# Reordered interleaving of attention, projection and LayerNorm steps in the shared step schedule

A Trainium2 kernel in raw Bass, reviewed for correctness before it was run.

## The reference

~~~python
import numpy as np
import jax
import jax.numpy as jnp
def _softmax(x, axis=-1):
    return jax.nn.softmax(x, axis=axis)
def _gelu(x):
    return jax.nn.gelu(x, approximate=True)
def _silu(x):
    return jax.nn.silu(x)
def _sigmoid(x):
    return jax.nn.sigmoid(x)
def _layernorm(x, axis=-1, eps=1e-05):
    m = jnp.mean(x, axis=axis, keepdims=True)
    v = jnp.var(x, axis=axis, keepdims=True)
    return (x - m) / jnp.sqrt(v + eps)
def _scatter_add(tgt, idx, src, axis=0):
    return tgt.at[idx].add(src)
def _segment_sum(src, seg, n):
    return jax.ops.segment_sum(src, seg, n)
kernel_name = 'mk_xattn_seq_d2_seqx_r4_293345'
def setup_inputs(seed: int=0):
    np.random.seed(seed)
    _w = jnp.asarray
    def _rec_inputs():
        import jax
        import jax.numpy as jnp
        _rk = jax.random.key(seed)
        x = -0.0002928 + 1 * jax.random.normal(jax.random.fold_in(_rk, 1), (16, 256, 256), jnp.float32)
        _lenS = 256 - jax.random.randint(jax.random.fold_in(_rk, 7), (16,), 0, max(1, 256 // 4) + 1, jnp.int32)
        _lenS2 = 256 - jax.random.randint(jax.random.fold_in(_rk, 8), (16,), 0, max(1, 256 // 4) + 1, jnp.int32)
        _ctx_1024P = jax.random.normal(jax.random.fold_in(_rk, 11), (16, 16, 256), jnp.float32)
        _ctx_1024c = jax.random.dirichlet(jax.random.fold_in(_rk, 511), 0.3 * jnp.ones((16,), jnp.float32), (16, 256))
        _ctx_1024t = jnp.einsum('bsk,bkd->bsd', _ctx_1024c, _ctx_1024P)
        _ctx_1024t = _ctx_1024t * jax.lax.rsqrt(jnp.mean(jnp.square(_ctx_1024t)) + 1e-12) * 0.953939
        ctx_1024 = -1.39393e-06 + 0.999914 * (_ctx_1024t + 0.3 * jax.random.normal(jax.random.fold_in(_rk, 611), (16, 256, 256), jnp.float32))
        _validS = jnp.arange(256)[None, :] < _lenS[:, None]
        _validS2 = jnp.arange(256)[None, :] < _lenS2[:, None]
        _causal = jnp.tril(jnp.ones((256, 256), dtype=bool))
        mask_BxSxS2_bf0 = jnp.logical_not(jnp.ones((16, 256, 256), dtype=bool))
        mask_SxS_ik1 = jnp.where(jnp.broadcast_to(_validS[0:1, :], (256, 256)), 1, 0).astype(jnp.int32)
        return (x, ctx_1024, mask_BxSxS2_bf0, mask_SxS_ik1)
    x, ctx_1024, mask_BxSxS2_bf0, mask_SxS_ik1 = _rec_inputs()
    def _L0_xattn_setup():
        import jax, jax.numpy as jnp
        import numpy as np
        B, S, D_MODEL, H, DH = (2, 512, 256, 16, 64)
        LN_EPS = 1e-05
        key = jax.random.key(seed)
        ks = jax.random.split(key, 12)
        sc_in = 1.0 / np.sqrt(D_MODEL)
        sc_hd = 1.0 / np.sqrt(H * DH)
        return {'Q': jax.random.normal(ks[0], (B, S, D_MODEL), jnp.float32), 'K': jax.random.normal(ks[1], (B, S, D_MODEL), jnp.float32), 'V': jax.random.normal(ks[2], (B, S, D_MODEL), jnp.float32), 'attn_mask': jnp.zeros((B, S, S), dtype=bool), 'Wq': jax.random.normal(ks[3], (D_MODEL, H * DH), jnp.float32) * sc_in, 'bq': jax.random.normal(ks[4], (H * DH,), jnp.float32) * 0.01, 'Wk': jax.random.normal(ks[5], (D_MODEL, H * DH), jnp.float32) * sc_in, 'bk': jax.random.normal(ks[6], (H * DH,), jnp.float32) * 0.01, 'Wv': jax.random.normal(ks[7], (D_MODEL, H * DH), jnp.float32) * sc_in, 'bv': jax.random.normal(ks[8], (H * DH,), jnp.float32) * 0.01, 'Wo': jax.random.normal(ks[9], (H * DH, D_MODEL), jnp.float32) * sc_hd, 'bo': jax.random.normal(ks[10], (D_MODEL,), jnp.float32) * 0.01, 'gamma': jnp.ones((D_MODEL,), jnp.float32), 'beta': jnp.zeros((D_MODEL,), jnp.float32)}
    _L0_xattn_all = _L0_xattn_setup()
    _L0_xattn_in = {k: v for k, v in _L0_xattn_all.items() if k in ('Wq', 'bq', 'Wk', 'bk', 'Wv', 'bv', 'Wo', 'bo', 'gamma', 'beta')}
    del _L0_xattn_all
    def _L1_xattn_setup():
        import jax, jax.numpy as jnp
        import numpy as np
        D_MODEL = 256
        N_HEAD = 16
        D_FF = 1024
        EPS = 1e-05
        def _linear(x, w, b):
            return jnp.einsum('bli,io->blo', x, w) + b
        def _layernorm(x, g, b):
            mu = jnp.mean(x, -1, keepdims=True)
            var = jnp.mean(jnp.square(x - mu), -1, keepdims=True)
            return (x - mu) * jax.lax.rsqrt(var + EPS) * g + b
        def _attention(q, k, v, mask):
            B, Lq, D = q.shape
            H = N_HEAD
            hd = D // H
            qh = q.reshape(B, Lq, H, hd)
            kh = k.reshape(B, k.shape[1], H, hd)
            vh = v.reshape(B, v.shape[1], H, hd)
            scores = jnp.einsum('bqhd,bkhd->bhqk', qh, kh) / jnp.sqrt(jnp.float32(hd)).astype(q.dtype)
            if mask is not None:
                scores = jnp.where(mask[None, None] != 0, jnp.finfo(scores.dtype).min, scores)
            p = jax.nn.softmax(scores, axis=-1)
            out = jnp.einsum('bhqk,bkhd->bqhd', p, vh).reshape(B, Lq, D)
            return out
        key = jax.random.key(seed)
        ks = jax.random.split(key, 32)
        B, L, S, D, F = (2, 512, 512, D_MODEL, D_FF)
        std = 0.02
        inp = {'tgt': jax.random.normal(ks[0], (B, L, D), jnp.float32), 'memory': jax.random.normal(ks[1], (B, S, D), jnp.float32), 'tgt_mask': jnp.triu(jnp.ones((L, L), jnp.int32), k=1)}
        names = ['q', 'k', 'v', 'o', 'cq', 'ck', 'cv', 'co']
        for i, n in enumerate(names):
            inp[n + '_w'] = jax.random.normal(ks[2 + i], (D, D), jnp.float32) * std
            inp[n + '_b'] = jnp.zeros((D,), jnp.float32)
        inp['lin1_w'] = jax.random.normal(ks[12], (D, F), jnp.float32) * std
        inp['lin1_b'] = jnp.zeros((F,), jnp.float32)
        inp['lin2_w'] = jax.random.normal(ks[13], (F, D), jnp.float32) * std
        inp['lin2_b'] = jnp.zeros((D,), jnp.float32)
        for i, n in enumerate(['ln1', 'ln2', 'ln3']):
            inp[n + '_g'] = jnp.ones((D,), jnp.float32)
            inp[n + '_b'] = jnp.zeros((D,), jnp.float32)
        return inp
    _L1_xattn_all = _L1_xattn_setup()
    _L1_xattn_in = {k: v for k, v in _L1_xattn_all.items() if k in ('q_w', 'q_b', 'k_w', 'k_b', 'v_w', 'v_b', 'o_w', 'o_b', 'cq_w', 'cq_b', 'ck_w', 'ck_b', 'cv_w', 'cv_b', 'co_w', 'co_b', 'lin1_w', 'lin1_b', 'lin2_w', 'lin2_b', 'ln1_g', 'ln1_b', 'ln2_g', 'ln2_b', 'ln3_g', 'ln3_b')}
    del _L1_xattn_all
    return {'x': x, 'ctx_1024': ctx_1024, 'mask_BxSxS2_bf0': mask_BxSxS2_bf0, 'mask_SxS_ik1': mask_SxS_ik1, 'L0_xattn_Wq': _L0_xattn_in['Wq'], 'L0_xattn_bq': _L0_xattn_in['bq'], 'L0_xattn_Wk': _L0_xattn_in['Wk'], 'L0_xattn_bk': _L0_xattn_in['bk'], 'L0_xattn_Wv': _L0_xattn_in['Wv'], 'L0_xattn_bv': _L0_xattn_in['bv'], 'L0_xattn_Wo': _L0_xattn_in['Wo'], 'L0_xattn_bo': _L0_xattn_in['bo'], 'L0_xattn_gamma': _L0_xattn_in['gamma'], 'L0_xattn_beta': _L0_xattn_in['beta'], 'L1_xattn_q_w': _L1_xattn_in['q_w'], 'L1_xattn_q_b': _L1_xattn_in['q_b'], 'L1_xattn_k_w': _L1_xattn_in['k_w'], 'L1_xattn_k_b': _L1_xattn_in['k_b'], 'L1_xattn_v_w': _L1_xattn_in['v_w'], 'L1_xattn_v_b': _L1_xattn_in['v_b'], 'L1_xattn_o_w': _L1_xattn_in['o_w'], 'L1_xattn_o_b': _L1_xattn_in['o_b'], 'L1_xattn_cq_w': _L1_xattn_in['cq_w'], 'L1_xattn_cq_b': _L1_xattn_in['cq_b'], 'L1_xattn_ck_w': _L1_xattn_in['ck_w'], 'L1_xattn_ck_b': _L1_xattn_in['ck_b'], 'L1_xattn_cv_w': _L1_xattn_in['cv_w'], 'L1_xattn_cv_b': _L1_xattn_in['cv_b'], 'L1_xattn_co_w': _L1_xattn_in['co_w'], 'L1_xattn_co_b': _L1_xattn_in['co_b'], 'L1_xattn_lin1_w': _L1_xattn_in['lin1_w'], 'L1_xattn_lin1_b': _L1_xattn_in['lin1_b'], 'L1_xattn_lin2_w': _L1_xattn_in['lin2_w'], 'L1_xattn_lin2_b': _L1_xattn_in['lin2_b'], 'L1_xattn_ln1_g': _L1_xattn_in['ln1_g'], 'L1_xattn_ln1_b': _L1_xattn_in['ln1_b'], 'L1_xattn_ln2_g': _L1_xattn_in['ln2_g'], 'L1_xattn_ln2_b': _L1_xattn_in['ln2_b'], 'L1_xattn_ln3_g': _L1_xattn_in['ln3_g'], 'L1_xattn_ln3_b': _L1_xattn_in['ln3_b']}
def reference(x, ctx_1024, mask_BxSxS2_bf0, mask_SxS_ik1, L0_xattn_Wq, L0_xattn_bq, L0_xattn_Wk, L0_xattn_bk, L0_xattn_Wv, L0_xattn_bv, L0_xattn_Wo, L0_xattn_bo, L0_xattn_gamma, L0_xattn_beta, L1_xattn_q_w, L1_xattn_q_b, L1_xattn_k_w, L1_xattn_k_b, L1_xattn_v_w, L1_xattn_v_b, L1_xattn_o_w, L1_xattn_o_b, L1_xattn_cq_w, L1_xattn_cq_b, L1_xattn_ck_w, L1_xattn_ck_b, L1_xattn_cv_w, L1_xattn_cv_b, L1_xattn_co_w, L1_xattn_co_b, L1_xattn_lin1_w, L1_xattn_lin1_b, L1_xattn_lin2_w, L1_xattn_lin2_b, L1_xattn_ln1_g, L1_xattn_ln1_b, L1_xattn_ln2_g, L1_xattn_ln2_b, L1_xattn_ln3_g, L1_xattn_ln3_b):
    import jax
    import jax.numpy as jnp
    def _L0_xattn_ref(Q, K, V, attn_mask, Wq, bq, Wk, bk, Wv, bv, Wo, bo, gamma, beta):
        import jax, jax.numpy as jnp
        import numpy as np
        B, S, D_MODEL, H, DH = (2, 512, 256, 16, 64)
        LN_EPS = 1e-05
        b, s, _ = Q.shape
        q = (Q @ Wq + bq).reshape(b, s, H, DH).transpose(0, 2, 1, 3)
        k = (K @ Wk + bk).reshape(b, s, H, DH).transpose(0, 2, 1, 3)
        v = (V @ Wv + bv).reshape(b, s, H, DH).transpose(0, 2, 1, 3)
        scale = 1.0 / jnp.sqrt(jnp.asarray(DH, q.dtype))
        scores = jnp.einsum('bhqd,bhkd->bhqk', q, k) * scale
        scores = jnp.where(attn_mask[:, None, :, :], jnp.asarray(-1000000000.0, scores.dtype), scores)
        attn = jax.nn.softmax(scores, axis=-1)
        ctx = jnp.einsum('bhqk,bhkd->bhqd', attn, v)
        ctx = ctx.transpose(0, 2, 1, 3).reshape(b, s, H * DH)
        out = ctx @ Wo + bo + Q
        mu = jnp.mean(out, axis=-1, keepdims=True)
        var = jnp.var(out, axis=-1, keepdims=True)
        return (out - mu) * jax.lax.rsqrt(var + LN_EPS) * gamma + beta
    def _L1_xattn_ref(tgt, memory, tgt_mask, q_w, q_b, k_w, k_b, v_w, v_b, o_w, o_b, cq_w, cq_b, ck_w, ck_b, cv_w, cv_b, co_w, co_b, lin1_w, lin1_b, lin2_w, lin2_b, ln1_g, ln1_b, ln2_g, ln2_b, ln3_g, ln3_b):
        import jax, jax.numpy as jnp
        import numpy as np
        D_MODEL = 256
        N_HEAD = 16
        D_FF = 1024
        EPS = 1e-05
        def _linear(x, w, b):
            return jnp.einsum('bli,io->blo', x, w) + b
        def _layernorm(x, g, b):
            mu = jnp.mean(x, -1, keepdims=True)
            var = jnp.mean(jnp.square(x - mu), -1, keepdims=True)
            return (x - mu) * jax.lax.rsqrt(var + EPS) * g + b
        def _attention(q, k, v, mask):
            B, Lq, D = q.shape
            H = N_HEAD
            hd = D // H
            qh = q.reshape(B, Lq, H, hd)
            kh = k.reshape(B, k.shape[1], H, hd)
            vh = v.reshape(B, v.shape[1], H, hd)
            scores = jnp.einsum('bqhd,bkhd->bhqk', qh, kh) / jnp.sqrt(jnp.float32(hd)).astype(q.dtype)
            if mask is not None:
                scores = jnp.where(mask[None, None] != 0, jnp.finfo(scores.dtype).min, scores)
            p = jax.nn.softmax(scores, axis=-1)
            out = jnp.einsum('bhqk,bkhd->bqhd', p, vh).reshape(B, Lq, D)
            return out
        q = _linear(tgt, q_w, q_b)
        k = _linear(tgt, k_w, k_b)
        v = _linear(tgt, v_w, v_b)
        tgt2 = _linear(_attention(q, k, v, tgt_mask), o_w, o_b)
        x = _layernorm(tgt + tgt2, ln1_g, ln1_b)
        q = _linear(x, cq_w, cq_b)
        k = _linear(memory, ck_w, ck_b)
        v = _linear(memory, cv_w, cv_b)
        tgt2 = _linear(_attention(q, k, v, None), co_w, co_b)
        x = _layernorm(x + tgt2, ln2_g, ln2_b)
        tgt2 = _linear(jax.nn.relu(_linear(x, lin1_w, lin1_b)), lin2_w, lin2_b)
        x = _layernorm(x + tgt2, ln3_g, ln3_b)
        return x
    x = _L0_xattn_ref(x, ctx_1024, ctx_1024, mask_BxSxS2_bf0, L0_xattn_Wq, L0_xattn_bq, L0_xattn_Wk, L0_xattn_bk, L0_xattn_Wv, L0_xattn_bv, L0_xattn_Wo, L0_xattn_bo, L0_xattn_gamma, L0_xattn_beta)
    x = _L1_xattn_ref(x, ctx_1024, mask_SxS_ik1, L1_xattn_q_w, L1_xattn_q_b, L1_xattn_k_w, L1_xattn_k_b, L1_xattn_v_w, L1_xattn_v_b, L1_xattn_o_w, L1_xattn_o_b, L1_xattn_cq_w, L1_xattn_cq_b, L1_xattn_ck_w, L1_xattn_ck_b, L1_xattn_cv_w, L1_xattn_cv_b, L1_xattn_co_w, L1_xattn_co_b, L1_xattn_lin1_w, L1_xattn_lin1_b, L1_xattn_lin2_w, L1_xattn_lin2_b, L1_xattn_ln1_g, L1_xattn_ln1_b, L1_xattn_ln2_g, L1_xattn_ln2_b, L1_xattn_ln3_g, L1_xattn_ln3_b)
    return x
_drawn_inputs = setup_inputs
def setup_inputs(seed=0):
    import zlib
    import numpy as np
    out = dict(_drawn_inputs(seed))
    spreads = {'L0_xattn_gamma': (1.0, 0.2),
     'L0_xattn_beta': (0.0, 0.1),
     'L1_xattn_q_b': (0.0, 0.8),
     'L1_xattn_k_b': (0.0, 2.0),
     'L1_xattn_v_b': (0.0, 0.292),
     'L1_xattn_o_b': (0.0, 0.1),
     'L1_xattn_cq_b': (0.0, 0.8),
     'L1_xattn_ck_b': (0.0, 2.0),
     'L1_xattn_cv_b': (0.0, 0.276),
     'L1_xattn_co_b': (0.0, 0.1),
     'L1_xattn_lin1_b': (0.0, 0.1),
     'L1_xattn_lin2_b': (0.0, 0.1),
     'L1_xattn_ln1_g': (1.0, 0.2),
     'L1_xattn_ln1_b': (0.0, 0.1),
     'L1_xattn_ln2_g': (1.0, 0.2),
     'L1_xattn_ln2_b': (0.0, 0.1),
     'L1_xattn_ln3_g': (1.0, 0.2),
     'L1_xattn_ln3_b': (0.0, 0.1)}
    factors = {'L0_xattn_bq': 30.428,
     'L0_xattn_bk': 64.0,
     'L0_xattn_bv': 7.418,
     'L0_xattn_bo': 6.301,
     'L1_xattn_q_w': 8.0,
     'L1_xattn_k_w': 8.0,
     'L1_xattn_cq_w': 8.0,
     'L1_xattn_ck_w': 8.0}
    for name, (base, spread) in spreads.items():
        noise = np.random.default_rng([zlib.crc32(name.encode()), seed]).standard_normal(out[name].shape)
        drawn = base * np.exp(spread * noise) if base else spread * noise
        out[name] = jnp.asarray(drawn.astype(out[name].dtype))
    for name, factor in factors.items():
        out[name] = (out[name] * factor).astype(out[name].dtype)
    return out
~~~

## The kernel before

This version passed the check below.

Parts that the change does not touch are left out, as marked.

~~~python
from contextlib import ExitStack
import numpy as np
import concourse.bass as bass
from concourse import mybir
ALU = mybir.AluOpType
ACT = mybir.ActivationFunctionType
F32 = mybir.dt.float32
F32R = mybir.dt.float32r
BF16 = mybir.dt.bfloat16
I32 = mybir.dt.int32
U8 = mybir.dt.uint8
P = 128
BATCH, TOK, D = 16, 256, 256
TT, DT = TOK // P, D // P
HEADS = 16
PAIRS, QUADS = HEADS // 2, HEADS // 4
DH0, DH1 = 64, D // HEADS
INNER = HEADS * DH0
FF = 1024
SLOT = 32
EPS = 1e-5
BIG = 2.0 ** 127
SCALE = {"A": DH0 ** -0.5, "B": DH1 ** -0.5, "C": DH1 ** -0.5}
P_RING, PT_RING = 4, 3
LAG_R = 1
DVE_JOBS = {"q": 4, "v": 4, "kc": 1, "wo": 1, "qs": 1, "ks": 1, "os": 1, "qc": 1, "oc": 1, "hd": 2,
            "y": 1}
ACT_JOBS = {"xT": 1, "cT": 1, "k": 4, "vc": 1, "x1T": 1, "vs": 1, "x2T": 1, "x3T": 1, "h": 2}
STREAM_A = {"A", "q", "v", "vc", "wo", "xT", "cT", "k", "kc", "ln0", "load"}
LN_STEPS = {"ln0": 3, "ln1": 3, "ln2": 3, "ln3": 5}
Q0_RING = 2
def schedule(a, b):
    job = lambda name, i=0: ("J", name, i)
    pairs = lambda name, *ps: [(name, p) for p in ps]
    steps = []
    def attend(order, after, drained=((), (), ())):
        n = len(order)
        turn_at = [g + (3 if all(o[0] != "A" for o in order[g:g + 4]) and g + 4 <= n else 2)
                   for g in range(n)]
        waiting = []
        for g in range(n + 3):
            if g < n:
                steps.append(("S",) + order[g])
            steps.extend(waiting)
            waiting = []
            if 0 <= g - LAG_R < n:
                steps.append(("R",) + order[g - LAG_R])
            for i in range(n):
                if turn_at[i] == g:
                    name, p = order[i]
                    steps.append(("T", name, p))
                    if p % 2:
                        waiting.append(("AV", name, p // 2))
            steps.extend(after.get(order[g], []) if g < n else drained[g - n])
    k_spread, q_spread = ("DMA", "C", "k"), ("DMA", "C", "q")
    kc = [job("kc"), ("DMA", "C", "save")]
    ends_b = [job("os"), ("LN", "ln1", 0), job("x2T"), job("qc"), q_spread]
    mlp = [job("x3T"), job("h", 0), job("hd", 0), job("h", 1), job("hd", 1)]
    ends_mlp = [job("y"), ("LN", "ln3", 0), ("IO", "store", 0)]
    b_spread = [("DMA", "B", "save"), job("qs"), ("DMA", "B", "q"), job("vs")]
    starts_b = [job("x1T"), job("ks")] + b_spread
    if a and b:
        steps += [job("xT"), job("cT"), ("IO", "load", 0), job("q", 0), job("k", 0), job("v", 0),
                  job("x1T"), job("v", 1), job("ks")] + b_spread + [job("k", 1)]
        attend(pairs("A", 0, 1) + pairs("B", *range(8)) + pairs("A", 2, 3, 4, 5),
               {("A", 1): [job("q", 1)], ("B", 2): [job("q", 2)], ("B", 5): [job("k", 2)], ("B", 7): [k_spread],
                ("A", 4): [job("os")], ("A", 5): [("LN", "ln1", 0)]},
               ([job("x2T"), job("v", 2)], [job("qc"), q_spread, job("v", 3), job("q", 3)],
                [job("k", 3)]))
        attend(pairs("C", *range(8)) + pairs("A", 6, 7), {},
               ([job("oc")], [("LN", "ln2", 0)], mlp))
        steps += [job("vc"), ends_mlp[0]] + kc + ends_mlp[1:] + [job("wo"), ("LN", "ln0", 0)]
    elif a:
        steps += [job("xT"), job("cT"), ("IO", "load", 0), job("q", 0), job("k", 0), job("q", 1),
                  job("k", 1)] + [job("v", i) for i in range(4)] + [job("k", 2), job("k", 3)]
        attend(pairs("A", *range(8)), {("A", 1): [job("q", 2)], ("A", 3): [job("q", 3)]})
        steps += [job("vc")] + kc + [job("wo"), ("LN", "ln0", 0)]
    else:
        steps += starts_b
        attend(pairs("B", *range(8)), {("B", 7): [k_spread]})
        steps += ends_b
        attend(pairs("C", *range(8)), {})
        steps += [job("oc"), ("LN", "ln2", 0)] + mlp + ends_mlp
    return steps
class Body:
    def __init__(self, a, b, before=None):
        self.a, self.b, self.before = a, b, before
        self.steps = schedule(a is not None, b is not None)
        self.pairs = [s[1:] for s in self.steps if s[0] == "S"]
    def batch(self, name):
        return self.a if name in STREAM_A else self.b
    def slot(self, name, p, ring):
        return self.pairs.index((name, p)) % ring
    def earlier(self, step, back, same):
        mine = [s for s in self.steps if same(s)]
        i = mine.index(step) - back
        if i >= 0:
            return mine[i], self.batch(mine[i][1])
        if self.before is None:
            return None
        last = [s for s in schedule(True, False) if same(s)][i]
        assert last[1] in STREAM_A and last == [s for s in schedule(True, True) if same(s)][i]
        return last, self.before
def program(nc, io):
    with ExitStack() as ctx:
        def sb(name, shape, dt=F32):
            return ctx.enter_context(nc.sbuf_tensor(name, shape, dt))
        def sem(name):
            return ctx.enter_context(nc.semaphore(name))
        wq0, wk0, wv0 = (sb(n, [P, DT, INNER]) for n in ("wq0", "wk0", "wv0"))
        wo0 = sb("wo0", [P, INNER // P, D])
        w1 = {n: sb("w_" + n, [P, DT, D]) for n in ("q", "k", "v", "cq", "ck", "cv")}
        w1o = {n: sb("w_" + n, [P, DT, D]) for n in ("o", "co")}
        wl1 = sb("wl1", [P, DT, FF])
        wl2 = sb("wl2", [P, FF // P, D])
        col = {n: sb("col_" + n, [P, k]) for n, k in
               (("bq0", 8), ("bk0", 8), ("bv0", 8), ("q", DT), ("k", DT), ("cq", DT), ("ck", DT),
                ("l1", FF // P), ("v", DT), ("cv", DT), ("g0", DT), ("b0", DT), ("g1", DT), ("b1", DT), ("g2", DT), ("b2", DT))}
        row = {n: sb("row_" + n, [P, k]) for n, k in
               (("bo0", D), ("g0", D), ("b0", D), ("g1", D), ("b1", D), ("g2", D), ("b2", D), ("g3", D), ("b3", D))}
        ident = sb("ident", [P, P])
        zero = sb("zero", [P, 1])
        minus_half, eps = sb("minus_half", [P, TT]), sb("eps", [P, TT])
        x_tok, c_tok = sb("x_tok", [P, TT, D]), sb("c_tok", [P, TT, D])
        mask_u8 = sb("mask_u8", [P, TT, TOK], U8)
        mask_a = sb("mask_a", [P, TT, TOK], BF16)
        mask_b = sb("mask_b", [P, TT, TOK], BF16)
        x_t, c_t = sb("x_t", [P, DT, TOK]), sb("c_t", [P, DT, TOK])
        qz0 = sb("qz0", [P, Q0_RING * HEADS // 4, TOK])
        k0_ctx = sb("k0_ctx", [P, PAIRS, TOK])
        v0 = sb("v0", [P, TT, INNER])
        prob = sb("prob", [P, P_RING, 2, TT, TOK])
        prob_t = sb("prob_t", [P, PT_RING, 2, TT, TOK])
        ext, sums, recip = (sb(n, [P, P_RING, 2, TT]) for n in ("ext", "sums", "recip"))
        qk = sb("qk", [P, DT, TOK])
        k_hl, q_hl = sb("k_hl", [P, 2, DT, TOK]), sb("q_hl", [P, 2, DT, TOK])
        k4 = sb("k4", [P, PAIRS, TOK], F32R)
        q4 = sb("q4", [P, HEADS, TOK], F32R)
        h_t = sb("h_t", [P, FF // P, TOK])
        v1 = {"B": sb("v_self", [P, TT, HEADS, SLOT]), "C": sb("v_cross", [P, TT, HEADS, SLOT])}
        ctx1 = sb("ctx1", [P, DT, TOK])
        y_a, y_b = sb("y_a", [P, TT, D]), sb("y_b", [P, TT, D])
        res_a, res_ab, res_b = (sb(n, [P, TT, D]) for n in ("res_a", "res_ab", "res_b"))
        y_out = sb("y_out", [P, TT, D])
        xb_t = sb("xb_t", [P, DT, TOK])
        stats = {s: sb("stats_" + s, [P, TT, 6]) for s in "ab"}
        mv = {s: sb("mv_" + s, [P, TT, 2]) for s in "ab"}
        rstd = {s: sb("rstd_" + s, [P, TT]) for s in "ab"}
        var_eps = {s: sb("var_eps_" + s, [P, TT]) for s in "ab"}
        landing = {n: prob[:, 0, 0, 0, :] if i == 0 else prob[:, 0, 0, 1, :] if i == 1 else prob[:, 0, 1, 0, :]
                   for i, n in enumerate(("o", "co", "l2"))}
        bank = lambda n: ctx.enter_context(nc.psum_tensor(n, [P, 512], F32))
        ps_s = [bank("ps_s0"), bank("ps_s1")]
        ps_t = [bank("ps_t0"), bank("ps_t1")]
        ps_av = bank("ps_av")
        ps_gd = [bank("ps_gd0"), bank("ps_gd1")]
        ps_ga = bank("ps_ga")
        two = lambda t: t[:, :].rearrange("p (a n) -> p a n", a=2)
        w_in = {n: sem("w_in_" + n) for n in ("proj0", "out0", "attn1", "rows1", "mlp", "small", "mask")}
        x_in, m_in = sem("x_in"), sem("m_in")
        out_done = sem("out_done")
        const_ready = sem("const_ready")
        dve_const = sem("dve_const")
        mask_read = sem("mask_read")
        mask_b_ready = sem("mask_b_ready")
        pool_step = sem("pool_step")
        att = "ABC"
        small = len(col) - 2 + len(row) + 3
        SPREAD = {"k": 4, "q": 9}
        scored = {s: sem("scored_" + s) for s in att}
        masked = {s: sem("masked_" + s) for s in att}
        exped = {s: sem("exped_" + s) for s in att}
        recipd = {s: sem("recipd_" + s) for s in att}
        normed = {s: sem("normed_" + s) for s in att}
        turned = {s: sem("turned_" + s) for s in att}
        pt_act = {s: sem("pt_act_" + s) for s in att}
        pt_dve = {s: sem("pt_dve_" + s) for s in att}
        weighed = {s: sem("weighed_" + s) for s in att}
        ctx_out = {s: sem("ctx_out_" + s) for s in att}
        CTX_OUTS = {"A": QUADS, "B": DT, "C": DT}
        filled = {n: sem("filled_" + n) for n in {**DVE_JOBS, **ACT_JOBS}}
        taken = {n: sem("taken_" + n) for n in {**DVE_JOBS, **ACT_JOBS}}
        q_split = {s: sem("q_split_" + s) for s in "BC"}
        k_split = {s: sem("k_split_" + s) for s in "BC"}
        k_saved = {s: sem("k_saved_" + s) for s in "BC"}
        spread_k = {s: sem("spread_k_" + s) for s in "BC"}
        spread_q = {s: sem("spread_q_" + s) for s in "BC"}
        k_parts = {s: nc.dram_tensor("k_parts_" + s, (2, D, TOK), F32) for s in "BC"}
        q_parts = nc.dram_tensor("q_parts", (2, D, TOK), F32)
        lns = ("ln0", "ln1", "ln2", "ln3")
        ln_dve = {n: sem("dve_" + n) for n in lns}
        ln_rstd = {n: sem("rstd_" + n) for n in lns}
        res_ready = {n: sem("res_" + n) for n in ("x", "ln0", "ln1", "ln2")}
        tok_view = lambda t: t.rearrange("b (t p) d -> p b t d", p=P)
        x_d, c_d, m_d, o_d = (tok_view(io[n]) for n in
                              ("x", "ctx_1024", "mask_BxSxS2_bf0", "out"))
        wide = lambda n: io[n].rearrange("(k p) n -> p k n", p=P)
        column = lambda n: io[n].rearrange("(k p) -> p k", p=P)
        L0, L1 = "L0_xattn_", "L1_xattn_"
        def count(b, per, n):
            return b * per + n
        def jobs_of(name):
            return DVE_JOBS.get(name) or ACT_JOBS[name]
        ring = {**{n: (lambda s: s[0] == "J" and s[1] in DVE_JOBS) for n in DVE_JOBS},
                **{n: (lambda s: s[0] == "J" and s[1] in ACT_JOBS) for n in ACT_JOBS}}
        def bank_of(body, step):
            if step[1] in ACT_JOBS:
                return ps_ga
            mine = [s for s in body.steps if ring[step[1]](s)]
            return ps_gd[mine.index(step) % 2]
        LN_AFTER = {"wo": "ln0", "os": "ln1", "oc": "ln2", "y": "ln3"}
        LN_ROWS = {"ln0": ("g0", "b0"), "ln1": ("g1", "b1"), "ln2": ("g2", "b2"), "ln3": ("g3", "b3")}
        def bodies(eng, peel_last=False):
            yield Body(0, None)
            with eng.Fori(0, BATCH - 1 - peel_last) as it:
                yield Body(it + 1, it, before=it)
            if peel_last:
                yield Body(BATCH - 1, BATCH - 2, before=BATCH - 2)
            yield Body(None, BATCH - 1, before=BATCH - 1)
        block = ctx.enter_context(nc.Block())
        @block.sync
        def _(sp):
            def load(body, step):
                b = body.a
                if isinstance(b, int) and b == BATCH - 1:
                    return
                sp.wait_ge(filled["cT"], count(b, 1, 1))
                sp.wait_ge(res_ready["x"], count(b, 1, 1))
                sp.dma_start(x_tok[:, :, :].unsqueeze(1), x_d[:, bass.ds(b + 1, 1)]).then_inc(x_in, 16)
                sp.dma_start(c_tok[:, :, :].unsqueeze(1), c_d[:, bass.ds(b + 1, 1)]).then_inc(x_in, 16)
                sp.wait_ge(mask_read, count(b, 1, 1))
                sp.dma_start(mask_u8[:, :, :].unsqueeze(1), m_d[:, bass.ds(b + 1, 1)]).then_inc(m_in, 16)
            def store(body, step):
                b = body.b
                sp.wait_ge(ln_dve["ln3"], count(b, 5, 5))
                sp.dma_start(o_d[:, bass.ds(b, 1)], y_out[:, :, :].unsqueeze(1)).then_inc(out_done, 16)
            def save_keys(body, step):
                s = step[1]
                b = body.b if s == "B" else body.a
                sp.wait_ge(k_split[s], count(b, 2, 2))
                if body.b is not None:
                    if s == "C":
                        sp.wait_ge(spread_k["C"], count(body.b, 16 * SPREAD["k"], 16 * SPREAD["k"]))
                sp.dma_start(k_parts[s][:, :, :].rearrange("a (d p) t -> p (a d) t", p=P),
                             k_hl[:, :, :, :].rearrange("p a d t -> p (a d) t")).then_inc(k_saved[s], 16)
            def spread_keys(body, step):
                s, b = step[1], body.b
                sp.wait_ge(k_saved[s], count(b, 16, 16))
                if s == "C":
                    sp.wait_ge(scored["B"], count(b, HEADS, HEADS))
                for block in range(4):
                    sp.dma_start(k4[32 * block:32 * block + 32, :, :].bitcast(F32),
                                 k_parts[s][block % 2].rearrange("(p r) t -> r p t", r=2 * DH1)
                                 ).then_inc(spread_k[s], 16)
            def spread_queries(body, step):
                s, b = step[1], body.b
                sp.wait_ge(q_split[s], count(b, 2, 2))
                sp.dma_start(q_parts[:, :, :].rearrange("a (d p) t -> p (a d) t", p=P),
                             q_hl[:, :, :, :].rearrange("p a d t -> p (a d) t")).then_inc(spread_q[s], 16)
                if s == "B":
                    spread_keys(body, step)
                sp.wait_ge(spread_q[s], count(b, 16 * SPREAD["q"], 16))
                for block in range(4):
                    for e in range(2):
                        rows = slice(32 * block + DH1 * e, 32 * block + DH1 * (e + 1))
                        src = q_parts[block // 2].rearrange("(p e r) t -> e r p t", e=2, r=DH1)
                        sp.dma_start(q4[rows, e:HEADS:2, :].bitcast(F32), src[e]).then_inc(spread_q[s], 16)
            sp.dma_start(x_tok[:, :, :], x_d[:, 0]).then_inc(x_in, 16)
            sp.dma_start(c_tok[:, :, :], c_d[:, 0]).then_inc(x_in, 16)
            sp.dma_start(mask_u8[:, :, :], m_d[:, 0]).then_inc(m_in, 16)
            sp.dma_start(qk[:, :, :].bitcast(I32), io["mask_SxS_ik1"].rearrange("(t p) k -> p t k", p=P)
# ... lines 272 to 283 left out
            for n in ("v", "cv"):
                src = io[f"{L1}{n}_b"].rearrange("(o f j d) -> f j d o", o=DT, f=2, d=DH1)
                for f in range(2):
                    for j in range(4):
                        r = j * SLOT + f * DH1
                        sp.dma_start(col[n][r:r + DH1, :], src[f, j], allow_slow_non_contiguous=True
                                     ).then_inc(w_in["rows1"], 16)
            sp.dma_start(wl1[:, :, :], wide(L1 + "lin1_w")).then_inc(w_in["mlp"], 16)
            sp.dma_start(wl2[:, :, :], wide(L1 + "lin2_w")).then_inc(w_in["mlp"], 16)
            for body in bodies(sp, peel_last=True):
                for step in body.steps:
                    if step[:2] == ("IO", "load"):
                        load(body, step)
# ... lines 297 to 302 left out
        def _(pe):
# ... lines 304 to 308 left out
            def product(out, lhs, rhs):
                n = len(lhs)
                for i in range(n):
                    last = nc.tensor.matmul(out, lhs[i], rhs[i], start=i == 0, stop=i == n - 1)
# ... lines 313 to 325 left out
            def tokens_out(ps, src, w):
# ... lines 327 to 330 left out
                return last
            def job(body, step):
                _, name, i = step
                b = body.batch(name)
                first = body.before is None
                ps = two(bank_of(body, step))
                wait_bank_free(body, step)
# ... lines 338 to 352 left out
                elif name == "kc":
                    if first:
                        pe.wait_ge(w_in["attn1"], 16 * len(w1))
                    last = columns_out(ps, w1["ck"], 0, c_t)
                elif name == "vc":
                    if first:
                        pe.wait_ge(w_in["attn1"], 16 * len(w1))
                    last = tokens_out(ps, c_t, w1["cv"])
                elif name == "wo":
# ... lines 362 to 365 left out
                elif name == "x1T":
                    pe.wait_ge(ln_dve["ln0"], count(b, 3, 3))
                    last = transposes(ps, y_a)
                elif name in ("x2T", "x3T"):
                    pe.wait_ge(ln_dve["ln1" if name == "x2T" else "ln2"], count(b, 3, 3))
                    last = transposes(ps, y_b)
                elif name in ("qs", "ks", "qc"):
                    pe.wait_ge(taken["x2T" if name == "qc" else "x1T"], count(b, 1, 1))
                    last = columns_out(ps, w1[{"qs": "q", "ks": "k", "qc": "cq"}[name]], 0, xb_t)
                elif name == "vs":
                    last = tokens_out(ps, xb_t, w1["v"])
                elif name in ("os", "oc"):
                    s = "B" if name == "os" else "C"
                    pe.wait_ge(ctx_out[s], count(b, DT, DT))
                    pe.wait_ge(w_in["rows1"], 16 * 32)
                    last = tokens_out(ps, ctx1, w1o["o" if name == "os" else "co"])
                elif name in ("h", "hd"):
                    pe.wait_ge(taken["x3T"], count(b, 1, 1))
                    pe.wait_ge(w_in["mlp"], 32)
                    last = columns_out(ps, wl1, 2 * i + (FF // P // 2 if name == "hd" else 0), xb_t)
                elif name == "y":
# ... lines 387 to 413 left out
            def turn(body, step):
# ... lines 415 to 419 left out
                for e in range(2):
# ... lines 421 to 423 left out
                    for kt in range(TT):
                        for qt in range(TT):
                            last = nc.tensor.transpose(two(ps_t[e])[:, kt, qt * P:(qt + 1) * P],
                                                       src[:, e, qt, kt * P:(kt + 1) * P], ident[:, :])
                    last.then_inc(turned[s], 1)
            def weigh(body, step):
                _, s, quad = step
# ... lines 431 to 435 left out
                else:
                    pe.wait_ge(taken["vs" if s == "B" else "vc"], count(b, 1, 1))
                last_quad = body.earlier(step, 1, lambda x: x[0] == "AV")
                if last_quad and (s == "A" or quad % 2 == 0):
                    (_, s0, q0), b0 = last_quad
                    pe.wait_ge(ctx_out[s0], count(b0, CTX_OUTS[s0], q0 + 1 if s0 == "A" else q0 // 2 + 1))
# ... lines 442 to 450 left out
                else:
                    for kt in range(TT):
                        for j in range(4):
                            h = 4 * quad + j
                            pt = prob_t[:, body.slot(s, 2 * quad + j // 2, PT_RING)]
                            last = nc.tensor.matmul(ps_av[j * SLOT:(j + 1) * SLOT, 0:TOK],
                                                    v1[s][:, kt, h, :], pt[:, j % 2, kt, :],
                                                    start=kt == 0 and quad % 2 == 0,
                                                    stop=kt == TT - 1 and quad % 2 == 1,
                                                    tile_position=(0, j * SLOT))
                last.then_inc(weighed[s], 1)
            pe.wait_ge(const_ready, 1)
            for body in bodies(pe):
                for step in body.steps:
                    {"J": job, "S": scores, "T": turn, "AV": weigh}.get(step[0], lambda *_: None)(body, step)
        @block.scalar
        def _(act):
# ... lines 468 to 485 left out
            act.wait_ge(w_in["small"], 16 * small)
            def job(body, step):
                _, name, i = step
                b = body.batch(name)
# ... lines 490 to 497 left out
                if name in ("vs", "vc"):
# ... lines 499 to 504 left out
                    return
                if name in ("x1T", "x2T", "x3T"):
                    n = str(int(name[1]) - 1)
                    for d in range(DT):
# ... lines 509 to 531 left out
            def evac_turned(body, step):
                _, s, p = step
                act.wait_ge(turned[s], count(body.batch(s), HEADS, 2 * p + 1))
                nc.scalar.activation(prob_t[:, body.slot(s, p, PT_RING), 0], two(ps_t[0]),
                                     ACT.Copy).then_inc(pt_act[s], 1)
            def evac_weighed(body, step):
                _, s, quad = step
                if s != "A" and quad % 2 == 0:
                    return
                act.wait_ge(weighed[s], count(body.batch(s), QUADS, quad + 1))
# ... lines 542 to 553 left out
            for body in bodies(act):
                for step in body.steps:
                    {"J": job, "S": exps, "T": evac_turned, "AV": evac_weighed}.get(
                        step[0], lambda *_: None)(body, step)
        @block.vector
        def _(dve):
# ... lines 560 to 576 left out
            def held(value):
                return value if isinstance(value, int) else dve.to_reg(value)
            def job(body, step):
                _, name, i = step
                b = body.batch(name)
# ... lines 582 to 597 left out
                elif name == "v":
                    half, t = i // TT, i % TT
                    nc.vector.tensor_copy(v0[:, t, half * 512:half * 512 + 512], bank[:, :]
                                          ).then_inc(taken[name], 1)
                elif name in ("qs", "qc", "ks", "kc"):
                    s = "B" if name[1] == "s" else "C"
                    bias = col[{"qs": "q", "qc": "cq", "ks": "k", "kc": "ck"}[name]]
                    parts, done = (q_hl, q_split[s]) if name[0] == "q" else (k_hl, k_split[s])
                    if name == "qs":
                        dve.wait_ge(k_split["B"], count(b, 2, 2))
                    elif name == "ks":
                        dve.wait_ge(k_split["C"], count(b, 2, 2))
                    elif name == "qc":
                        dve.wait_ge(q_split["B"], count(b, 2, 2))
                    elif body.b is not None:
                        dve.wait_ge(q_split["C"], count(body.b, 2, 2))
                    nc.vector.tensor_tensor(qk[:, :, :], ps, bias[:, :].unsqueeze(2).to_broadcast([P, DT, TOK]),
                                            ALU.add).then_inc(taken[name], 1)
                    if name == "ks":
                        dve.wait_ge(k_saved["C"], count(b, 16, 16))
                    elif name == "kc" and body.b is not None:
                        dve.wait_ge(k_saved["B"], count(body.b, 16, 16))
                    dve.wait_ge(taken[name], count(b, 1, 1))
# ... lines 621 to 632 left out
            def residual(name, b, ps):
                ln = LN_AFTER[name]
                k, y, res = ("a", y_a, res_a) if ln == "ln0" else ("b", y_b, {"ln1": res_ab}.get(ln, res_b))
                before = {"ln0": "x", "ln1": "ln0", "ln2": "ln1", "ln3": "ln2"}[ln]
                n = 1 if before == "x" else 2
                dve.wait_ge(res_ready[before], count(b, n, n))
# ... lines 639 to 666 left out
            def extremes(body, step):
                _, s, p = step
                b = body.batch(s)
                slot = body.slot(s, p, P_RING)
                if s == "A" and p == 0:
                    dve.wait_ge(mask_read, count(b, 1, 1))
                for e in range(2):
# ... lines 674 to 689 left out
            def evac_turned(body, step):
                _, s, p = step
                dve.wait_ge(turned[s], count(body.batch(s), HEADS, 2 * p + 2))
                nc.vector.tensor_copy(prob_t[:, body.slot(s, p, PT_RING), 1], two(ps_t[1])).then_inc(pt_dve[s], 1)
            for body in bodies(dve):
                for step in body.steps:
                    {"J": job, "LN": layer_norm, "S": extremes, "R": reciprocals, "T": evac_turned}.get(
                        step[0], lambda *_: None)(body, step)
        @block.gpsimd
        def _(pool):
# ... lines 700 to 704 left out
            pool.wait_ge(dve_const, 1)
            def job(body, step):
                _, name, i = step
                b = body.batch(name)
# ... lines 709 to 741 left out
            for body in bodies(pool):
                for step in body.steps:
                    {"J": job, "LN": next_residual, "R": normalize}.get(
                        step[0], lambda *_: None)(body, step)
_OUT = (BATCH, TOK, D)
def kernel(**inputs):
# ... lines 748 to 751 left out
    io = {n: nc.dram_tensor(n, a.shape, mybir.dt.from_np(a.dtype), kind="ExternalInput").ap()
          for n, a in arrays.items()}
    io["out"] = nc.dram_tensor("out", _OUT, F32, kind="ExternalOutput").ap()
# ... lines 755 to 757 left out
~~~

## The change

The change rearranges the one step list that every engine walks, so that TensorE has ready work while it waits for transposed probabilities to be copied out of PSUM. For the small-head streams, the product with V now goes behind the next transpose; around the large-head stream and in the drain it goes ahead of the transposes. Projection jobs and LayerNorm move in front of the transposes of their turn, and a new `late` table holds the one job that follows them. The arithmetic, buffers and semaphore counts stay as they were.

~~~diff
--- before.py
+++ after.py
@@ -32,27 +32,37 @@
 def schedule(a, b):
     job = lambda name, i=0: ("J", name, i)
     pairs = lambda name, *ps: [(name, p) for p in ps]
     steps = []
-    def attend(order, after, drained=((), (), ())):
-        n = len(order)
+    def attend(order, after, late=None, drained=((), (), ())):
+        n, late = len(order), late or {}
         turn_at = [g + (3 if all(o[0] != "A" for o in order[g:g + 4]) and g + 4 <= n else 2)
                    for g in range(n)]
         waiting = []
         for g in range(n + 3):
             if g < n:
                 steps.append(("S",) + order[g])
-            steps.extend(waiting)
-            waiting = []
             if 0 <= g - LAG_R < n:
                 steps.append(("R",) + order[g - LAG_R])
+            large = g < n and order[g][0] == "A"
+            if large:
+                steps.extend(waiting)
+                waiting = []
+            steps.extend(after.get(order[g], []) if g < n else drained[g - n])
+            if g >= n:
+                steps.extend(waiting)
+                waiting = []
+            turned = []
             for i in range(n):
                 if turn_at[i] == g:
                     name, p = order[i]
                     steps.append(("T", name, p))
+                    steps.extend(waiting)
+                    waiting = []
                     if p % 2:
-                        waiting.append(("AV", name, p // 2))
-            steps.extend(after.get(order[g], []) if g < n else drained[g - n])
+                        turned.append(("AV", name, p // 2))
+            waiting += turned
+            steps.extend(late.get(order[g], []) if g < n else [])
     k_spread, q_spread = ("DMA", "C", "k"), ("DMA", "C", "q")
     kc = [job("kc"), ("DMA", "C", "save")]
     ends_b = [job("os"), ("LN", "ln1", 0), job("x2T"), job("qc"), q_spread]
     mlp = [job("x3T"), job("h", 0), job("hd", 0), job("h", 1), job("hd", 1)]
@@ -62,14 +72,16 @@
     if a and b:
         steps += [job("xT"), job("cT"), ("IO", "load", 0), job("q", 0), job("k", 0), job("v", 0),
                   job("x1T"), job("v", 1), job("ks")] + b_spread + [job("k", 1)]
         attend(pairs("A", 0, 1) + pairs("B", *range(8)) + pairs("A", 2, 3, 4, 5),
-               {("A", 1): [job("q", 1)], ("B", 2): [job("q", 2)], ("B", 5): [job("k", 2)], ("B", 7): [k_spread],
-                ("A", 4): [job("os")], ("A", 5): [("LN", "ln1", 0)]},
-               ([job("x2T"), job("v", 2)], [job("qc"), q_spread, job("v", 3), job("q", 3)],
-                [job("k", 3)]))
-        attend(pairs("C", *range(8)) + pairs("A", 6, 7), {},
-               ([job("oc")], [("LN", "ln2", 0)], mlp))
+               {("A", 1): [job("q", 1)], ("B", 2): [job("q", 2)], ("B", 5): [job("k", 2)],
+                ("A", 2): [k_spread], ("A", 5): [("LN", "ln1", 0)]},
+               {("A", 4): [job("os")]},
+               ([job("x2T"), job("v", 2)], [job("qc"), q_spread, job("v", 3)],
+                [job("q", 3), job("k", 3)]))
+        attend(pairs("C", *range(8)) + pairs("A", 6, 7), {}, {},
+               ([], [job("oc")], [("LN", "ln2", 0)]))
+        steps += mlp
         steps += [job("vc"), ends_mlp[0]] + kc + ends_mlp[1:] + [job("wo"), ("LN", "ln0", 0)]
     elif a:
         steps += [job("xT"), job("cT"), ("IO", "load", 0), job("q", 0), job("k", 0), job("q", 1),
                   job("k", 1)] + [job("v", i) for i in range(4)] + [job("k", 2), job("k", 3)]
~~~

## The check

The check is the build for the chip, then a run in the instruction-level simulator with its race detector on. The run must end, and the outputs must be finite and agree with the reference within bounds. The ways it can end:

A. it passes
B. a data race: two accesses to the same memory (SBUF, PSUM or DRAM) that nothing orders, a PSUM bank conflict among them
C. a semaphore race: a wait that different increments can meet, or an increment or clear that is not ordered with a wait and can change what the wait sees
D. deadlock or hang: instructions wait on each other for ever, whether the build finds the cycle, the simulator stops, or the run times out
E. NaN or inf turns up in an output or on the way
F. wrong values: finite, but they differ from the reference by more than the check allows
G. a read of memory that was never written or still holds another tile's data, or an access out of bounds
H. the build refuses the kernel: no space, an operand or instruction that the hardware rules do not allow, or a check of the builder such as low-precision accumulation
I. the chip stops the program with an error

## The review, before the run

Only `schedule` changes. Each engine filters the same list, so two questions decide the outcome. Does any wait now point at a later step, and does any unguarded buffer depend on an order that has changed?

**New list, merged body, first `attend`** (order A0 A1 B0–B7 A2–A5, n=14). TensorE sees:
- S A1, q1; S B0, T A0; S B1, T A1; S B2, q2; S B3, T B0, AV A0; S B4, T B1.
- S B5, k2, T B2, AV B0; S B6, T B3; S B7, T B4, AV B1, T B5; S A2, AV B2, T B6.
- S A3, T B7; S A4, AV B3, T A2, os; S A5, T A3.
- x2T, v2, AV A1, T A4; qc, v3, T A5; q3, k3, AV A2.

**`prob_t`, the place that deserves the least trust.** Both `evac_turned` functions wait only on `turned[s]`, never on `weighed`. With `PT_RING` 3, the AV that read pair i-3 must therefore precede T of pair i on TensorE. The skill's TensorE page says matmuls finish in program order, so the increment on the transpose covers that AV.
- B1 (index 3) reuses the slot of A0; AV A0 is before T B1.
- B3 (5) reuses B0; AV B0 is before T B3.
- B5 (7) reuses B2; AV B1 falls between T B4 and T B5, because the flush sits inside the transpose loop.
- B7 (9) reuses B4; AV B2 is before T B6. A3 (11) reuses B6; AV B3 is before T A2.
- A5 (13) reuses A2; AV A1 is before T A4. C1 (15) reuses A4; AV A2 closes the first part.
- C3, C5, C7 and A7 repeat the pattern with AV C0, C1, C2 and C3.
- A transpose now placed before a pending AV uses the third slot: T B2 takes slot 1 while AV B0 reads slots 2 and 0.
- The first and last bodies hold too: T A3 follows AV A0, and B5 follows AV B1.

**Lost steps.** The last transpose is at g=n+1, and `if g >= n` flushes at n+2. Every AV is emitted once, in the old order.

**`ps_av`.** B and C accumulate over two quads. The AV order is unchanged (A0, B0–B3, A1, A2, C0–C3, A3), so no A quad splits a group. The `ctx_out` wait refers to an earlier evacuation.

**Job banks.** The DVE job order is still q0 v0 v1 ks qs q1 q2 os v2 qc v3 q3 oc hd0 hd1 y kc wo. That is 18 jobs, so bank parity carries across bodies. The ACT job order is unchanged as well. The tails of `schedule(True, False)` and `schedule(True, True)` still agree per kind, so the assertion in `earlier` holds for the filters shown.

**Deadlock.**
- os follows AV B3 through `late`, so `ctx_out["B"]` comes earlier in the list.
- x2T follows LN ln1. qc needs the bank of os, which DVE releases before it.
- DVE's evacuation of T A3 now follows ln1, which needs nothing from that transpose.
- AV A1 waits on that evacuation, and AV A2 follows v3. S A6 follows q3 and k3.
- Every moved wait that is visible points backwards.

**Other buffers.**
- v2 and v3 write half 1 of `v0`, while the delayed AV A1 reads half 0.
- q2 and q3 still follow the scores that read their `qz0` slots.
- `ctx1`: os precedes the C evacuations.
- `prob`: the relative order of S and T is unchanged.
- `q4`: qc still follows S B7.
- `k4`: `k_spread` moves in the list, but SP runs its DMAs in the same order and still waits on `scored["B"]`.
- GpSimd's J, LN and R order is identical.

**Semaphores and numerics.** Each semaphore gets the same increments per body, in the same order within its step kind. No operand or dtype changes. The new positional arguments of `attend` match all its calls.

**Residual doubt.** The bodies of `turn`, `exps` and the Pool job are partly hidden, and one could lean on an order that moved.

Chances: A 93%, B 3%, C 0.5%, D 2%, E 0.3%, F 0.5%, G 0.2%, H 0.4%, I 0.1%.

Forecast: A

## The result

The version passed the check.

## Why

The pass confirms that the new list keeps every dependence the run exercised. Most of it can be traced, because all engines filter one list and each walks it in order. The code inside each step is unchanged, so a new cycle would need a wait that only a later step can meet.

**`prob_t` against the delayed AV.** Both `evac_turned` functions wait on `turned[s]` alone, so in the printed code they rely on TensorE's order to protect a slot with `PT_RING` 3. The Trainium skill, "TensorE: Matmul & The Clock Gate", says matmuls start and complete in program order. The increment on a transpose therefore also vouches for every AV ahead of it.

The tightest turn is g=9 of the first `attend` in the merged body, which emits T B4, AV B1, T B5. AV B1 reads pairs B2 and B3 (indices 4 and 5, slots 1 and 2). B4 (index 6) goes into slot 0, which AV B0 has finished with. B5 (index 7) goes into slot 1, so AV B1 must come first. It does, because `steps.extend(waiting)` stands inside `for i in range(n)`.

With the flush after that loop, the list would read T B4, T B5, AV B1. The evacuation of T B5 could then overwrite slot 1 while AV B1 reads it, which is a data race (not run).

A second tight place has no transpose at g=4. AV A0 then waits until after T B0, which takes the free slot 2, and still precedes T B1, which reuses slot 0.

**`oc` in the second drain.** The job waits with `pe.wait_ge(ctx_out[s], count(b, DT, DT))`, and the last C count needs AV C3. T C7 falls at g=9, so AV C3 is pending when g=10 begins. The old code flushed before the drained jobs; the new code flushes after `drained[g - n]`. The change moves `oc` from the first drained entry to the second, so AV C3 goes out at g=10 and `oc` at g=11.

Had `oc` stayed in the first entry, `oc` would stand in TensorE's queue with AV C3 behind it. `oc` would wait on `ctx_out["C"]`, ScalarE's `evac_weighed` would wait on `weighed["C"]`, and AV C3 would never issue: a deadlock (not run).

**`os` and the large stream.** At g=12 the order is S A4, AV B3, T A2, `os`. The flush under `if large` already puts AV B3 ahead, so `ctx_out["B"]` can be met.

**`v0`.** AV A2 reads half 1, which v2 and v3 fill. It is emitted at g=16, after v3 at g=15. AV A1 at g=14 reads half 0, so v2 just before it does not matter.

**Spread DMAs.** SP meets its DMA steps in the same order as before. `spread_keys` for C waits on `scored["B"]`, and S B7 is still earlier than `k_spread`.

**Ring positions.** The 18 DVE jobs keep their order, so `bank_of` gives the same banks. The AV order is A0, B0 to B3, A1, A2, C0 to C3, A3, so no A quad splits a two-quad group in `ps_av`.

The evidence does not settle how much slack the left-out waits in `turn`, the score and exp steps and the Pool job have. Nor does it show whether the new order is faster.

## On a chip

No chip run is shown. Reuse of `prob_t` rests on TensorE's in-order completion, which the skill page named above states for hardware, so that order should carry over. The left-out waits that keep ScalarE and VectorE off a PSUM bank in use by TensorE matter there too, since the Trainium skill, "PSUM — Partial Sum Buffer", says the chip does not arbitrate a bank collision: the run ends with an error status, and colliding reads mostly return wrong data.

## The review in hindsight

The forecast was right. The deciding step was to notice that the `prob_t` evacuations never wait on `weighed`, then to lay out TensorE's order and match each slot reuse to an earlier AV. It found that the flush inside the transpose loop protects B5.

The deadlock section has a real gap. It closes with "Every moved wait that is visible points backwards", yet never works through `oc`, whose place had to change because the flush now follows the drained jobs. Listing g=10 and g=11 of the second `attend` would have closed it: AV C3, T A6, then `oc`, T A7.

One reason is also off. "os follows AV B3 through `late`" credits the wrong line. A4 belongs to the large stream, so the flush under `if large` precedes `after` as well; `late` only puts `os` behind T A2.

## What to carry to other kernels

When several engines walk one step list, check a reorder by writing out the new list and looking for any wait that only a later step can meet. Look separately for buffers whose reuse is guarded only by one engine's order, and match each reuse to its last reader by slot number. When a flush of pending work moves past a group of jobs, recheck each job in that group that consumes what the flush produces.
